# A change to a kernel

A Trainium2 kernel in raw Bass. Each change is traced through the code before it is run; then its result is given, and at the end why.

## The inputs

From the reference program:

~~~python
kernel_name = 'mk_decoder_postln_d1_seqx_r8_180b69'
~~~

The reference program's inputs, by name, type and shape:

~~~text
x: float32 [4, 256, 256]
ctx_2048: float32 [4, 256, 256]
L0_attn_W_K: float32 [16, 128, 256]
L0_attn_W_Q: float32 [16, 128, 256]
L0_attn_W_V: float32 [16, 128, 256]
L0_attn_W_O: float32 [256, 2048]
L0_xattn_q_w: float32 [256, 256]
L0_xattn_q_b: float32 [256]
L0_xattn_k_w: float32 [256, 256]
L0_xattn_k_b: float32 [256]
L0_xattn_v_w: float32 [256, 256]
L0_xattn_v_b: float32 [256]
L0_xattn_k_img_w: float32 [256, 256]
L0_xattn_k_img_b: float32 [256]
L0_xattn_v_img_w: float32 [256, 256]
L0_xattn_v_img_b: float32 [256]
L0_xattn_o_w: float32 [256, 256]
L0_xattn_o_b: float32 [256]
L0_xattn_norm_q_w: float32 [256]
L0_xattn_norm_k_w: float32 [256]
L0_xattn_norm_k_img_w: float32 [256]
L0_ffn_gate_w: float32 [256, 8]
L0_ffn_gate_b: float32 [8]
L0_ffn_w1: float32 [8, 256, 1024]
L0_ffn_b1: float32 [8, 1024]
L0_ffn_w2: float32 [8, 1024, 256]
L0_ffn_b2: float32 [8, 256]
~~~

## The kernel

This version passes the check below. Parts that the changes do not touch are left out, as marked.

~~~python
import concourse.bass as bass
from concourse import mybir
from contextlib import ExitStack
def build_decoder_layer(nc, xT_d, x_d, w_attn_d, ctxT_d, w_x_d, qb_d, kb_d, vb_d, ob_d, nq_d, nk_d,
                        gate_w_d, gate_b_d, w1_d, b1_d, w2_d, b2_d, xs_d, ys_d, out_d):
    f32 = mybir.dt.float32
    f32r = mybir.dt.float32r
    bf16 = mybir.dt.bfloat16
    u32 = mybir.dt.uint32
    i32 = mybir.dt.int32
    ALU = mybir.AluOpType
    ACT = mybir.ActivationFunctionType
    AX = mybir.AxisListType
    P = 128
    D = 256
    DC = D // P
    B = x_d.shape[1] // 2
    TT = x_d.shape[1]
    N = TT * P
    S = N // B
# ... lines 21 to 24 left out
    XH = 16
    XD = D // XH
    ITEMS = XH * B
    E = w1_d.shape[0]
    F = w1_d.shape[3]
    FC = F // P
# ... lines 31 to 39 left out
    CAP = N
    EARLY = 2
    ctx = ExitStack()
    with ctx:
        def sem(name):
            return ctx.enter_context(nc.semaphore(name))
# ... lines 46 to 48 left out
        ident = sb(ctx, "ident", [P, P])
# ... lines 50 to 65 left out
        ctxT = sb(ctx, "ctxT", [P, DC, N])
        w_x = sb(ctx, "w_x", [P, 4, DC, D])
        rows_bc = sb(ctx, "rows_bc", [P, 5, D])
        vb_col = sb(ctx, "vb_col", [P, DC])
        w1 = [sb(ctx, f"w1_{i}", [P, DC, F]) for i in range(2)]
        w2 = [sb(ctx, f"w2_{i}", [P, FC, D]) for i in range(2)]
        b1 = sb(ctx, "b1", [P, E, FC])
        gate_w = sb(ctx, "gate_w", [P, DC, E])
# ... lines 74 to 86 left out
        before = sb(ctx, "before", [P, P], bf16)
# ... lines 88 to 103 left out
        xT_raw = sb(s1, "xT_raw", [P, DC, N])
        xT_hi = sb(s1, "xT_hi", [P, DC, N], f32r)
        xT_lo = sb(s1, "xT_lo", [P, DC, N], f32r)
# ... lines 107 to 127 left out
        XK1 = sb(s2, "XK1", [P, XH // 2, S], f32r)
        xT1 = sb(s2, "xT1", [P, DC, N])
        q_tok = sb(s2, "q_tok", [P, TT, D])
        stack_q = [sb(s2, f"stack_q{i}", [P, XH, 4 * XD], f32r) for i in range(2)]
        QS = [sb(s2, f"QS{i}", [P, XH // 2, S], f32r) for i in range(3)]
        XK2 = sb(s2, "XK2", [P, XH // 2, S], f32r)
        xPT = [sb(s2, f"xPT{i}", [P, 2, S]) for i in range(8)]
        xz = [sb(s2, f"xz{i}", [P, DC, S]) for i in range(2)]
        zt = [sb(s2, f"zt{i}", [P, S]) for i in range(2)]
        z_tok = [sb(s2, f"z_tok{i}", [P, S]) for i in range(2)]
        xnmax = [sb(s2, f"xnmax{i}", [P, 16]) for i in range(2)]
        xnmT = [sb(s2, f"xnmT{i}", [P, P], f32r) for i in range(2)]
# ... lines 140 to 142 left out
        XK0 = sb(s2, "XK0", [P, XH // 2, S], f32r)
# ... lines 144 to 160 left out
        xgT = sb(s3, "xgT", [P, DC, P])
# ... lines 162 to 167 left out
        bank = [ctx.enter_context(nc.psum_tensor(f"bank{i}", [P, 512], f32)) for i in range(8)]
        ps_qk = bank[0:2]
        ps_s = bank[2:4]
        ps_t = bank[4]
        ps_v = bank[5]
# ... lines 173 to 175 left out
        ps_xt = bank[6:8]
        ps_pv = bank[4]
        ps_m = bank[4]
# ... lines 179 to 182 left out
        names = """x_in0 x_in1 acc_in wqk_in0 wqk_in1 wv_in wo_in misc_in
# ... lines 184 to 186 left out
            pv_done zhi_ready zlo_ready o_done o_added chain
            x1_ready xt_done xt_evac
            xk_done xv_done k_ready k_ss v_ready q_done q_ready q_ss
            pool_step krs_ready stats_ready rstd_ready weights_ready ln_stats ln_rstd qrs_ready kst_ready qst_ready stk_done stk_evac_act stk_evac_dve const_ready padded v_ones
            xs_done xmax_ready xm_done xm_evac xm_in xst_done xexp_done xpv_done z_evac zt_done z_ready zb_done xz_evac
            xo_done xbias_ready xo_added
            x2_ready x2t_done x2t_evac g_in g_done sub_ready gexp_done sel_ready rank_done slots_ready cum_ready
            xs_written xgs_in w_in0 w_in1 b2_in xg_in xgt_done xgt_ready h_done h_gelu h_hi_ready h_split w2_hi_ready w2_split y_done y_evac y_stored
            ylo_in yhi_in0 yhi_in1 yhi_in2 yhi_in3 yhi_in4 yhi_in5 yhi_in6 yhi_in7 var_ready root_ready factors_ready out_ready out_written""".split()
        s = {n: sem(n) for n in names}
        block = ctx.enter_context(nc.Block())
        def pairs_loop(eng, body):
            body(0, first_pair=True)
            with eng.Fori(1, PAIRS - 1) as p:
                body(p)
            body(PAIRS - 1, last_pair=True)
        ROUNDS = [(0, TT - 4), (TT - 4, TT - 2), (TT - 2, TT)]
# ... lines 204 to 212 stand in the diff
        def is_last(p):
            return isinstance(p, int) and p == PAIRS - 1
        def head_of(p, st):
            return LAST_ORDER[st] if is_last(p) else (st // B, st % B)
        def o_order(p, st, first_pair):
            if st < 3:
                return [] if first_pair else [(p - 1, 2 + 2 * st), (p - 1, 3 + 2 * st)]
            if is_last(p):
                return [(p, 0), (p, 1)] if st == 5 else [(p, 2), (p, 3)] if st == 6 else []
            return [(p, 0), (p, 1)] if st == 7 else []
        def z_needed(p, t):
            return 8 * p + (3, 4, 7, 8)[t // 2] if is_last(p) else 8 * p + 5 + t // 2
        def stack_parts(u, normed):
            k = u // 2 % 2
            parts = (stack_k, stack_q)[k][u % 2]
            if k == 1:
                hi = parts[:, :, 0:2 * XD].rearrange("p h (a d) -> p h a d", a=2)
# ... lines 230 to 239 left out
        def _(sp):
# ... lines 241 to 257 left out
            for n, row in enumerate((qb_d, kb_d, ob_d, nq_d, nk_d)):
                sp.dma_start(rows_bc[:, n, :], row.partition_broadcast(P)).then_inc(s["misc_in"], 16)
# ... lines 260 to 272 left out
                sp.dma_start(ys_d[bass.ds((p + 1) * N, N), :].rearrange("(a b) d -> a (b d)", a=P),
                             w1[0][:, :, :].rearrange("p c f -> p (c f)")).then_inc(s["slots_zeroed"], 16)
                sp.wait_ge(s["wqk_split"], 2 * p + 4)
                sp.dma_start(w_raw[:, 1, :], w_attn_d[bass.ds(p + 2, 1), :, 1, :]).then_inc(s["wqk_in1"], 16)
            with sp.Fori(0, PAIRS - 2) as p:
                next_parts(p)
            sp.wait_ge(s["wo_split"], PAIRS - 1)
            sp.dma_start(w_raw[:, 3, :], w_attn_d[PAIRS - 1, :, 3, :]).then_inc(s["wo_in"], 16)
            for d, e in [(xs_d, e) for e in range(PAIRS - 2, E)] + [(ys_d, e) for e in range(PAIRS - 1, E)]:
                sp.dma_start(d[e * N:(e + 1) * N, :].rearrange("(a b) d -> a (b d)", a=P),
                             w1[0][:, :, :].rearrange("p c f -> p (c f)")).then_inc(s["slots_zeroed"], 16)
            sp.wait_ge(s["slots_zeroed"], 16 * (2 * E - 1))
            sp.wait_ge(s["y_stored"], 16)
            for e in range(2):
                sp.dma_start(w1[e][:, :, :], w1_d[e]).then_inc(s[f"w_in{e}"], 16)
                sp.dma_start(w2[e][:, :, :], w2_d[e]).then_inc(s[f"w_in{e}"], 16)
            for u in range(ITEMS // UNIT):
# ... lines 290 to 299 stand in the diff
            sp.wait_ge(s["xst_done"], ITEMS)
            sp.wait_ge(s["xs_written"], 16 * 2 * ROUNDS[1][1])
            for e in range(EARLY):
                sp.dma_start(xg_s[:, e, :], xs_d[e * CAP:e * CAP + P, :]).then_inc(s["xgs_in"], 16)
            sp.wait_ge(s["cum_ready"], 1)
            sp.wait_ge(s["xs_written"], 16 * 2 * TT)
            lo = EARLY
            for e in range(E):
                skip = sp.value_load(first_i[0:1, e:e + 1], min_val=0, max_val=N // P - 1) if e < EARLY else 0
                hi = sp.value_load(cum_i[0:1, e:e + 1], min_val=EARLY + 1, max_val=EARLY + 3 * E)
                with sp.Fori(lo, hi) as i:
                    sp.wait_ge(s["xgt_done"], i + 1)
                    row = nc.s_assert_within((i - lo + skip) * P + e * CAP, e * CAP, (e + 1) * CAP - P,
                                             skip_runtime_bounds_check_because="an expert has at most CAP tokens")
                    sp.dma_start(xg[:, :], xs_d[bass.ds(row, P), :]).then_inc(s["xg_in"], 16)
                lo = hi
            sp.wait_ge(s["xgt_done"], lo + 1)
# ... lines 317 to 322 left out
        def _(pool):
# ... lines 324 to 329 left out
            g.memset(ident[:, :], 0.0).then_inc(s["zeroed"], 1)
# ... lines 331 to 333 left out
            g.affine_select(out=ident[:, :], in_=ident[:, :], compare_op=ALU.not_equal, fill=1.0,
                            base=0, pattern=[[-1, P]], channel_multiplier=1).then_inc(s["ident_ready"], 1)
            for at in (0, 256):
                g.affine_select(out=mask[:, at:at + P], in_=mask[:, at:at + P], compare_op=ALU.is_ge,
# ... lines 338 to 445 left out
            pool.wait_ge(s["xt_done"], TT)
            for t in range(TT):
                g.tensor_tensor(acc[:, t, :], acc[:, t, :], rows_bc[:, 2, :], ALU.add).then_inc(s["xbias_ready"], 1)
# ... lines 449 to 469 left out
            for e in range(E):
# ... lines 471 to 476 left out
                        g.indirect_dma_start(y_lo[:, t, :], None, ys_d,
                                             bass.IndirectOffsetOnAxis(ap=slot_i[:, t, 0:1], axis=0))\
                            .then_inc(s["ylo_in"], 16)
                with pool.Fori(lo, hi) as i:
                    pool.wait_ge(s["y_evac"], i + 2)
                    row = nc.s_assert_within((i - lo + skip) * P + e * CAP, e * CAP, (e + 1) * CAP - P,
                                             skip_runtime_bounds_check_because="an expert has at most CAP tokens")
                    g.dma_start(ys_d[bass.ds(row, P), :], ys[:, :]).then_inc(s["y_stored"], 16)
                lo = hi
            pool.wait_ge(s["y_stored"], lo * 16 + 16)
            pool.nop(nofuse=True)
            for t in range(TT):
                g.indirect_dma_start(y_hi[:, t, :], None, ys_d,
                                     bass.IndirectOffsetOnAxis(ap=slot_i[:, t, 1:2], axis=0)).then_inc(s[f"yhi_in{t}"], 16)
        def o_bank(p, t):
            return ps_v if is_last(p) and t in (5, 7) else ps_o
# ... lines 493 to 499 stand in the diff
            batch, m = n // 8, n % 8
            return (6 * batch + (m + 1 if m < 4 else 5 + (m - 4) // 2), 2 * batch + (0 if m < 5 else (m - 3) // 2))
        def on_act(n):
            return n % 8 < 4 or n % 2 == 0
        @block.tensor
        def _(pe):
            mm = nc.tensor.matmul
            def three(out, lh, ll, rh, rl, start, stop):
                mm(out, lh, rh, start=start, stop=False)
                mm(out, lh, rl, start=False, stop=False)
                return mm(out, ll, rh, start=False, stop=stop)
            def qk_unit(p, hh, u, fill=False):
                n = 8 * p + 4 * hh + u
                if u == 0:
                    pe.wait_ge(s["wqk_split"], 2 * p + hh + 1)
                if not (fill and u < 2):
                    pe.wait_ge(s["qk_evac"], n - 1)
                cols = slice(u // 2 * 512, u // 2 * 512 + 512)
                for c in range(DC):
                    a = u % 2 * 256 + c * P
                    last = three(ps_qk[u % 2][:, :], wqk_hi[hh][:, a:a + P], wqk_lo[hh][:, a:a + P],
                                 xT_hi[:, c, cols], xT_lo[:, c, cols], c == 0, c == DC - 1)
                last.then_inc(s["qk_done"], 1)
            def v_unit(p, t, fill=False):
# ... lines 524 to 527 left out
                for c in range(DC):
                    last = three(ps_v[:, 0:D], xT_hi[:, c, t * P:(t + 1) * P], xT_lo[:, c, t * P:(t + 1) * P],
                                 wv_hi[:, c * 256:(c + 1) * 256], wv_lo[:, c * 256:(c + 1) * 256],
                                 c == 0, c == DC - 1)
                last.then_inc(s["v_done"], 1)
            def scores(p, st, first_pair):
# ... lines 534 to 537 left out
                ps, q_, k_ = ps_s[st % 2], QT[hh], KT[hh]
                at = b * S
                mm(ps[:, 0:P], q_[:, at:at + P], k_[:, at:at + P], start=True, stop=True)
                mm(ps[:, P:P + S], q_[:, at + P:at + S], k_[:, at:at + S], start=True, stop=True)\
                    .then_inc(s["s_done"], 1)
            def transposes(i, buf, fill=False):
# ... lines 544 to 546 left out
                for k in range(3):
                    last = nc.tensor.transpose(ps_t[:, k * P:(k + 1) * P], Pr[buf][:, k * P:(k + 1) * P], ident[:, :])
                last.then_inc(s["pt_done"], 1)
            def pv(p, st, fill=False):
# ... lines 551 to 556 left out
                mm(ps_z[:, 0:S], V[:, 2 * b, hh * DH:(hh + 1) * DH], PT[st % 2][:, 0:S], start=True, stop=False)
                mm(ps_z[:, P:S], V[:, 2 * b + 1, hh * DH:(hh + 1) * DH], PT[st % 2][:, S:S + P],
# ... lines 559 to 574 left out
            def xk_unit(t):
# ... lines 576 to 579 left out
                for c in range(DC):
                    last = mm(ps_v[:, 0:D], ctxT[:, c, t * P:(t + 1) * P], w_x[:, 1, c, :],
                              start=c == 0, stop=c == DC - 1)
                last.then_inc(s["xk_done"], 1)
            def xv_unit(t):
# ... lines 585 to 587 left out
                for c in range(DC):
                    last = mm(ps_qk[t % 2][:, 0:D], ctxT[:, c, t * P:(t + 1) * P], w_x[:, 2, c, :],
                              start=c == 0, stop=c == DC - 1)
# ... lines 591 to 630 left out
            pe.wait_ge(s["ident_ready"], 7)
            pairs_loop(pe, attend)
            transposes(STEPS - 1, 1)
            def stack_half(n):
                u, q = n // 2, n % 2
                pe.wait_ge(s[("kst_ready", "qst_ready")[u // 2 % 2]], u // 4 * 2 + u % 2 + 1)
                if n < 2:
                    pe.wait_ge(s["v_ready"], TT)
                else:
                    pe.wait_ge(s["stk_evac_act"], stack_reads(n - 2)[0])
                    if n > 6:
                        pe.wait_ge(s["stk_evac_dve"], stack_reads(n - 2)[1])
                for hp in range(4 * q, 4 * q + 4):
                    last = nc.tensor.transpose(ps_stack[q][:, (hp % 4) * P:(hp % 4 + 1) * P],
                                               (stack_k, stack_q)[u // 2 % 2][u % 2][:, 2 * hp:2 * hp + 2, :]
                                               .rearrange("p a n -> p (a n)").bitcast(f32), ident[:, :])
                last.then_inc(s["stk_done"], 1)
# ... lines 648 to 660 stand in the diff
                    t = 2 * b + j
                    for c in range(DC):
                        last = mm(q_bank(b)[:, j * D:(j + 1) * D], xT1[:, c, t * P:(t + 1) * P], w_x[:, 0, c, :],
                                  start=c == 0, stop=c == DC - 1)
                last.then_inc(s["q_done"], 1)
            def x_scores(i):
                b, h = i // XH, i % XH
                if h == 0:
                    pe.wait_ge(s["stk_evac_act"], stack_reads(8 * b + 7)[0])
                    pe.wait_ge(s["stk_evac_dve"], stack_reads(8 * b + 7)[1])
                if i >= 2:
                    pe.wait_ge(s["xmax_ready"], i - 1)
                elif i == 0:
                    pe.wait_ge(s["xt_evac"], 4)
                for qt in range(2):
                    last = mm(ps_s[i % 2][:, qt * S:(qt + 1) * S], QS[b % 3][head_rows(h), h // 2, qt * P:(qt + 1) * P],
                              XK[b % 3][head_rows(h), h // 2, :], start=True, stop=True)
                last.then_inc(s["xs_done"], 1)
            def m_unit(u):
# ... lines 680 to 690 stand in the diff
                    pe.wait_ge(s["xm_in"], 32 * (j // UNIT + 1))
                if j >= 2:
                    pe.wait_ge(s["xexp_done"], j - 1)
                for kc in range(2):
                    last = mm(ps_xt[j % 2][:, kc * S:(kc + 1) * S], XK[b % 3][head_rows(h), h // 2, kc * P:(kc + 1) * P],
                              QS[b % 3][head_rows(h), h // 2, :], start=True, stop=True)
                last.then_inc(s["xst_done"], 1)
            def x_pv(g):
                b = g // 4
                if g == 0:
                    pe.wait_ge(s["v_ready"], TT)
                    pe.wait_ge(s["q_ready"], 2)
                else:
                    pe.wait_ge(s["z_evac"], g)
                pe.wait_ge(s["xm_evac"], min(ITEMS // UNIT, (GROUP * g + 9) // UNIT + 1))
                pe.wait_ge(s["xexp_done"], GROUP * (g + 1))
                for kc in range(2):
                    for i in range(GROUP):
                        h = g % 4 * GROUP + i
                        last = mm(ps_pv[32 * i:32 * i + 32, 0:S], Vd[b][:, kc, h, :], xPT[h % 8][:, kc, :],
                                  start=kc == 0, stop=kc == 1)
                last.then_inc(s["xpv_done"], 1)
            def z_transposes(g):
                pe.wait_ge(s["z_evac"], g + 1)
                if g == 0:
                    pe.wait_ge(s["q_ready"], B)
                elif g % 2 == 0:
                    pe.wait_ge(s["xz_evac"], g // 2)
                for qt in range(2):
                    at = qt * S + g % 2 * P
                    last = nc.tensor.transpose(ps_zt[:, at:at + P], zt[g % 2][:, qt * P:(qt + 1) * P], ident[:, :])
                last.then_inc(s["zt_done"], 1)
            def z_back(u):
                pe.wait_ge(s["z_ready"], u + 1)
                for qt in range(2):
                    last = nc.tensor.transpose(ps_zt[:, qt * P:(qt + 1) * P], z_tok[u % 2][:, qt * P:(qt + 1) * P],
                                               ident[:, :])
                last.then_inc(s["zb_done"], 1)
            def xo_unit(t):
                b = t // 2
# ... lines 731 to 736 stand in the diff
                for c in range(DC):
                    last = mm(ps_stack[t % 2][:, 0:D], xz[b % 2][:, c, (t % 2) * P:(t % 2 + 1) * P], w_x[:, 3, c, :],
                              start=c == 0, stop=c == DC - 1)
                last.then_inc(s["xo_done"], 1)
            def x2t_unit(v):
                pe.wait_ge(s["x2_ready"], 2 * v + 2)
                if v >= 2:
                    pe.wait_ge(s["x2t_evac"], v - 1)
                for t in (2 * v, 2 * v + 1):
                    for c in range(DC):
                        at = (t % 2 * DC + c) * P
                        last = nc.tensor.transpose(ps_stack[v % 2][:, at:at + P], acc[:, t, c * P:(c + 1) * P], ident[:, :])
                last.then_inc(s["x2t_done"], 1)
            def gate_unit(r):
                t0, t1 = ROUNDS[r]
                pe.wait_ge(s["x2t_evac"], t1 // 2)
                pe.wait_ge(s["g_in"], 16 * 3)
                if r >= 1:
                    pe.wait_ge(s["xmax_ready"], ITEMS)
                for t in range(t0, t1):
                    for c in range(DC):
                        last = mm(gate_bank(r)[:, t * E:(t + 1) * E], xT1[:, c, t * P:(t + 1) * P], gate_w[:, c, :],
                                  start=c == 0, stop=c == DC - 1)
                last.then_inc(s["g_done"], 1)
            def rank_unit(r):
                t0, t1 = ROUNDS[r]
                end = t1 + 1 if t1 == TT else t1
                pe.wait_ge(s["sel_ready"], r + 1)
                out = ps_rank[:, 0:(TT + 1) * E].rearrange("p (t e) -> p t e", e=E)
                mm(out[:, t0:end, :], before[:, :], sel[:, t0:end, :],
                   start=True, stop=False)
                for t in range(end - 1):
                    a = max(t + 1, t0)
                    last = mm(out[:, a:end, :], ones_bf[:, :], sel[:, t:t + 1, :].to_broadcast([P, end - a, E]),
                              start=False, stop=t == end - 2)
                last.then_inc(s["rank_done"], 1)
            def xg_transposes(i):
# ... lines 774 to 779 left out
                for c in range(DC):
                    last = nc.tensor.transpose(bank[4][:, c * P:(c + 1) * P], src[:, c * P:(c + 1) * P], ident[:, :])
                last.then_inc(s["xgt_done"], 1)
            def ffn_tile(e, i):
                pe.wait_ge(s[f"w_in{e % 2}"], 32 * (e // 2 + 1))
                pe.wait_ge(s["xgt_ready"], i + 1)
                for f in range(FC):
                    pe.wait_ge(s["h_gelu"], i * FC + f + FC - 3)
                    for c in range(DC):
                        last = mm(ps_h[f % 4][:, 0:P], w1[e % 2][:, c, f * P:(f + 1) * P], xgT[:, c, :],
                                  start=c == 0, stop=c == DC - 1)
# ... lines 791 to 794 left out
                for f in range(FC):
                    if f in H_PARTS:
                        pe.wait_ge(s["h_split"], i * NP + NP + 1 + H_PARTS.index(f))
# ... lines 798 to 803 left out
            o_unit(PAIRS - 1, 4)
            q_unit(0)
            o_unit(PAIRS - 1, 5)
            o_unit(PAIRS - 1, 6)
            o_unit(PAIRS - 1, 7)
            stack_half(0)
            stack_half(1)
            xt_unit(2)
            xt_unit(3)
            for n in range(2, 8):
                stack_half(n)
            for i in range(STEPS_X):
                j = i - LAG
                b, h = i // XH, i % XH
                if 0 <= j < ITEMS:
                    x_scores_t(j)
                if i < ITEMS:
# ... lines 821 to 828 stand in the diff
                    z_transposes((j - 7) // GROUP)
                if i == 1:
                    q_unit(1)
                if i in (9, 10):
                    xt_unit(2 * i - 14)
                    xt_unit(2 * i - 13)
                if i in (12, 14):
                    q_unit((i - 8) // 2)
                if i in XO_AT:
# ... lines 838 to 849 stand in the diff
            gate_unit(2)
            xg_transposes(0)
            rank_unit(2)
            for e in range(EARLY):
                ffn_tile(e, e)
            pe.wait_ge(s["cum_ready"], 1)
            lo = EARLY
            for e in range(E):
                hi = pe.value_load(cum_i[0:1, e:e + 1], min_val=EARLY + 1, max_val=EARLY + 3 * E)
                with pe.Fori(lo, hi) as i:
                    ffn_tile(e, i)
                lo = hi
        @block.scalar
        def _(act):
            A = nc.scalar.activation
            def qk_evac(p, hh, u):
                act.wait_ge(s["qk_done"], 8 * p + 4 * hh + u + 1)
                dst = (QT if u % 2 == 0 else KT)[hh][:, u // 2 * 512:u // 2 * 512 + 512]
                A(dst, ps_qk[u % 2][:, :], ACT.Copy, scale=1.0 if u % 2 == 0 else -SCALE).then_inc(s["qk_evac"], 1)
            def v_evac(p, t):
                act.wait_ge(s["v_done"], TT * p + t + 1)
                A(V[:, t, :], ps_v[:, 0:D], ACT.Copy).then_inc(s["v_evac"], 1)
            def z_high(p, st):
                hh, b = head_of(p, st)
                act.wait_ge(s["pv_done"], 8 * p + st + 1)
                A(z_hi[:, hh, b * S:(b + 1) * S], ps_z[:, 0:S], ACT.Copy).then_inc(s["zhi_ready"], 1)
            def exps(p, st, first_pair):
# ... lines 877 to 880 left out
                A(Pr[buf][:, 0:P], Sm[buf][:, 0:P], ACT.Exp, bias=nmax[buf][:, 0:1], scale=-1.0,
                  accum_out=rsum[buf][:, 0:1])
                A(Pr[buf][:, P:384], Sm[buf][:, P:384], ACT.Exp, bias=nmax[buf][:, 1:2], scale=-1.0,
                  accum_out=rsum[buf][:, 1:2]).then_inc(s["exp_done"], 1)
            def k_squares(t):
# ... lines 886 to 888 left out
                A(junk[:, :], k_tok[:, t, :], ACT.Square, accum_out=kss[:, t:t + 1]).then_inc(s["k_ss"], 1)
            def xv_evac(t):
# ... lines 891 to 893 left out
                A(Vd[t // 2][:, t % 2, :, 0:XD], ps_qk[t % 2][:, 0:D].rearrange("p (h d) -> p h d", h=XH), ACT.Copy)\
# ... lines 895 to 922 left out
            def stack_read(n):
                b, k, j, q = n // 8, n // 4 % 2, n // 2 % 2, n % 2
                cols = slice(j * P, (j + 1) * P)
                if not on_act(n):
                    return
                act.wait_ge(s["stk_done"], n + 1)
                A((XK, QS)[k][b % 3][:, 4 * q:4 * q + 4, cols], ps_stack[q][:, :].rearrange("p (a n) -> p a n", a=4),
                  ACT.Copy).then_inc(s["stk_evac_act"], 1)
            def q_squares(t):
                act.wait_ge(s["q_ready"], t // 2 + 1)
                if t >= 1:
                    act.wait_ge(s["q_ss"], t)
                else:
                    act.wait_ge(s["k_ss"], TT)
                A(junk[:, :], q_tok[:, t, :], ACT.Square, accum_out=qss[:, t:t + 1]).then_inc(s["q_ss"], 1)
            def q_root(a, z):
                act.wait_ge(s["q_ss"], z)
                A(qrs[:, a:z], qss[:, a:z], ACT.Sqrt, scale=1.0 / D / XSCALE ** 2, bias=eps_q[:, 0:1])\
# ... lines 941 to 953 stand in the diff
                    act.wait_ge(s["xpv_done"], (j - 8) // GROUP + 1)
                A(xPT[j % 8][:, :, :], ps_xt[j % 2][:, :].rearrange("p (a n) -> p a n", a=2), ACT.Exp)\
                    .then_inc(s["xexp_done"], 1)
            def z_evac(g):
                act.wait_ge(s["xpv_done"], g + 1)
                if g >= 2:
                    act.wait_ge(s["zt_done"], g - 1)
                A(zt[g % 2][:, :], ps_pv[:, 0:S], ACT.Copy).then_inc(s["z_evac"], 1)
            def xz_evac(u):
                b = u // 2
                act.wait_ge(s["zb_done"], u + 1)
                if b >= 2:
                    act.wait_ge(s["xo_done"], 2 * (b - 1))
                A(xz[b % 2][:, u % 2, :], ps_zt[:, 0:S], ACT.Identity, bias=vb_col[:, u % 2:u % 2 + 1])\
                    .then_inc(s["xz_evac"], 1)
            def x2t_evac(v):
                act.wait_ge(s["x2t_done"], v + 1)
                A(xT1[:, :, 2 * v * P:(2 * v + 2) * P].rearrange("p c (t n) -> p t c n", t=2),
                  ps_stack[v % 2][:, :].rearrange("p (t c n) -> p t c n", t=2, c=DC), ACT.Copy).then_inc(s["x2t_evac"], 1)
            def w2_high(e, a=0, z=FC):
                act.wait_ge(s[f"w_in{e % 2}"], 32 * (e // 2 + 1))
                for f in range(a, z, 2):
                    last = A(w2_hi[e % 2][:, f:f + 2, :], w2[e % 2][:, f:f + 2, :], ACT.Copy)
                if z == FC:
                    last.then_inc(s["w2_hi_ready"], 1)
            def gate_exp():
                act.wait_ge(s["sub_ready"], 1)
                A(probs[:, :, :], probs[:, :, :], ACT.Exp).then_inc(s["gexp_done"], 1)
            def norm_root(count, a, z):
                act.wait_ge(s["var_ready"], count)
                A(rstd[:, a:z], mv[:, a:z, 1], ACT.Sqrt, bias=eps_ln[:, 0:1]).then_inc(s["root_ready"], 1)
            xt_evac(0)
            xt_evac(1)
            z_high(PAIRS - 1, 7)
            norm_root(1, 2, 4)
            act.wait_ge(s["k_ss"], TT)
            A(krs[:, 4:TT], kss[:, 4:TT], ACT.Sqrt, scale=1.0 / D, bias=eps_rms[:, 0:1]).then_inc(s["root_ready"], 1)
            act.wait_ge(s["misc_in"], 16 * 8)
            q_squares(0)
            q_squares(1)
            q_root(0, 2)
            for n in range(2):
                stack_read(n)
            xt_evac(2)
            xt_evac(3)
            for n in range(2, 8):
                stack_read(n)
# ... lines 1001 to 1008 stand in the diff
                    x_exps(j)
                if i >= UNIT and i % UNIT == 1 and i <= ITEMS + 1:
                    m_evac(i // UNIT - 1)
                if i == 3:
                    q_squares(2)
                    q_squares(3)
                    q_root(2, 4)
                if i == 7:
# ... lines 1017 to 1034 stand in the diff
            gate_exp()
            act.wait_ge(s["g_in"], 16 * 3)
            def gelus(e, i):
                for f in range(FC):
                    act.wait_ge(s["h_done"], i * FC + f + 1)
                    if f in H_PARTS:
                        act.wait_ge(s["h_split"], i * NP + 1 + H_PARTS.index(f))
                    A(hT[:, f, :], ps_h[f % 4][:, 0:P], ACT.Gelu_apprx_tanh, bias=b1[:, e, f:f + 1])\
                        .then_inc(s["h_gelu"], 1)
            for e in range(EARLY):
                gelus(e, e)
            act.wait_ge(s["cum_ready"], 1)
            lo = EARLY
            for e in range(E):
                hi = act.value_load(cum_i[0:1, e:e + 1], min_val=EARLY + 1, max_val=EARLY + 3 * E)
                if 1 <= e < E - 1:
                    act.wait_ge(s["y_done"], lo + 1)
# ... lines 1052 to 1056 left out
                if EARLY <= e + 1 < E:
                    w2_high(e + 1)
                lo = hi
            for g in range(TT // 2):
                norm_root(4 + g, 2 * g, 2 * g + 2)
                act.wait_ge(s["factors_ready"], g + 1)
                for t in (2 * g, 2 * g + 1):
                    A(acc[:, t, :], acc[:, t, :], ACT.Identity, scale=rstd[:, t:t + 1], bias=shift[:, t:t + 1])\
                        .then_inc(s["out_ready"], 1)
        @block.vector
        def _(dve):
# ... lines 1068 to 1076 left out
            def split_x(half):
                cols = slice(half * 512, (half + 1) * 512)
                dve.wait_ge(s[f"x_in{half}"], 16)
                for c in range(DC):
# ... lines 1081 to 1086 left out
            def mask_max(p, st, first_pair):
# ... lines 1088 to 1092 left out
                for a, z in ((0, P), (P, 384)):
                    last = v.tensor_tensor_reduce(out=Sm[buf][:, a:z], in0=ps_s[buf][:, a:z], in1=mask[:, a:z],
# ... lines 1095 to 1108 left out
            def z_low(p, st):
                hh, b = head_of(p, st)
                dve.wait_ge(s["zhi_ready"], 8 * p + st + 1)
                cols = slice(b * S, (b + 1) * S)
                v.tensor_tensor(z_lo[:, hh, cols], ps_z[:, 0:S], z_hi[:, hh, cols].bitcast(f32), ALU.subtract)\
# ... lines 1114 to 1121 left out
            def k_add(t):
# ... lines 1123 to 1125 left out
                v.tensor_tensor(k_tok[:, t, :], ps_v[:, 0:D], rows_bc[:, 1, :], ALU.add).then_inc(s["k_ready"], 1)
# ... lines 1127 to 1181 left out
            def stack_read(n):
                b, k, j, q = n // 8, n // 4 % 2, n // 2 % 2, n % 2
                cols = slice(j * P, (j + 1) * P)
                if on_act(n):
                    return
                dve.wait_ge(s["stk_done"], n + 1)
                v.tensor_copy(QS[b % 3][:, 4 * q:4 * q + 4, cols],
                              ps_stack[q][:, :].rearrange("p (a n) -> p a n", a=4)).then_inc(s["stk_evac_dve"], 1)
            def row_stats(t):
                chained(v.bn_stats(stats[:, t, :], acc[:, t, :]))
                return v.bn_aggr(mv[:, t, :], stats[:, t, :])
            def norm_apply(t, ready):
                v.tensor_scalar(acc[:, t, :], acc[:, t, :], mv[:, t, 0:1], rstd[:, t:t + 1],
                                ALU.subtract, ALU.mult).then_inc(ready, 1)
            def q_add(b):
                dve.wait_ge(s["q_done"], b + 1)
                v.tensor_tensor(q_tok[:, 2 * b:2 * b + 2, :], q_bank(b)[:, :].rearrange("p (t d) -> p t d", t=2),
                                rows_bc[:, 0, :].unsqueeze(1).to_broadcast([P, 2, D]), ALU.add).then_inc(s["q_ready"], 1)
            def x_max(i):
                h, u = i % UNIT, i // UNIT
# ... lines 1202 to 1208 stand in the diff
                dve.wait_ge(s["zt_done"], 2 * u + 2)
                if u >= 2:
                    dve.wait_ge(s["zb_done"], u - 1)
                z = ps_zt[:, :].rearrange("p (n d) -> p n d", d=2 * XD)
                chained(v.reciprocal(z_rinv[:, :], z[:, :, XD]))
                v.tensor_tensor(z_tok[u % 2][:, :].rearrange("p (n d) -> p n d", d=XD), z[:, :, 0:XD],
                                z_rinv[:, :].unsqueeze(2).to_broadcast([P, 16, XD]), ALU.mult).then_inc(s["z_ready"], 1)
            def xo_add(t, stats_sem="chain"):
                dve.wait_ge(s["xo_done"], t + 1)
                dve.wait_ge(s["xbias_ready"], TT)
                v.tensor_tensor(acc[:, t, :], acc[:, t, :], ps_stack[t % 2][:, 0:D], ALU.add).then_inc(s["xo_added"], 1)
                dve.wait_ge(s["xo_added"], t + 1)
                if stats_sem == "chain":
                    chained(row_stats(t))
                else:
                    row_stats(t).then_inc(s[stats_sem], 1)
            def over_experts(a, t0, t1):
# ... lines 1226 to 1240 left out
            def gate_select(r):
                t0, t1 = ROUNDS[r]
                n = t1 - t0
                chained(v.tensor_copy(top_f[:, t0:t1, :], top_i[:, t0:t1, 0:2]))
                for k, oneh in enumerate((first, second)):
                    last = v.tensor_tensor(oneh[:, t0:t1, :], iota_e[:, :].unsqueeze(1).to_broadcast([P, n, E]),
                                           over_experts(top_f[:, t0:t1, k], t0, t1), ALU.is_equal)
                chained(last)
                v.tensor_tensor(sel[:, t0:t1, :], first[:, t0:t1, :], second[:, t0:t1, :], ALU.add)\
                    .then_inc(s["sel_ready"], 1)
# ... lines 1251 to 1292 left out
            def xgt_evac(count_done):
                dve.wait_ge(s["xgt_done"], count_done)
                v.tensor_copy(xgT[:, :, :], bank[4][:, 0:D].rearrange("p (c n) -> p c n", c=DC))\
# ... lines 1296 to 1335 left out
            z_low(PAIRS - 1, 6)
            rows_stats(2, 4, "var_ready")
            z_low(PAIRS - 1, 7)
            o_add(PAIRS - 1, 4)
            chained(inverse(rstd[:, 2:4], 1))
            norm_apply(2, s["x1_ready"])
            norm_apply(3, s["x1_ready"])
            q_add(0)
            o_add(PAIRS - 1, 5)
            inverse(krs[:, 4:TT], 2).then_inc(s["krs_ready"], 1)
            o_add(PAIRS - 1, 6)
            chained(inverse(qrs[:, 0:2], 3))
            stack_make(2)
            stack_make(3)
            o_add(PAIRS - 1, 7)
            for n in range(4, 8):
                stack_read(n)
# ... lines 1353 to 1360 stand in the diff
                    q_add(1)
                if i == 4:
                    inverse(qrs[:, 2:4], 4).then_inc(s["qrs_ready"], 1)
                if i in (1, 3):
                    row_stats((i + 7) // 2).then_inc(s["ln_stats"], 1)
                if i in (5, 6):
                    row_stats(i + 1).then_inc(s["var_ready"] if i == 6 else s["ln_stats"], 1)
                if i == 8:
                    chained(inverse(rstd[:, 4:TT], 5))
                if i in (8, 9):
                    norm_apply(2 * i - 12, s["x1_ready"])
                    norm_apply(2 * i - 11, s["x1_ready"])
                if i in (13, 15):
                    q_add((i - 9) // 2)
                if b + 1 < B and h - 1 in STACK_AT[b + 1]:
# ... lines 1376 to 1404 stand in the diff
            chained(inverse(rstd[:, TT - 2:TT], 6))
            norm_apply(TT - 2, s["x2_ready"])
            norm_apply(TT - 1, s["x2_ready"])
            w2_low(0)
            gate_logits(2)
            gate_shift()
            gate_index(2)
            gate_select(2)
            xgt_evac(2)
            slots(2)
            count_tiles()
            gate_weights()
            dve.wait_ge(s["b2_in"], 16)
            for e in range(EARLY):
                h_splits(e)
                xgt_evac(e + 3)
                if e == 0:
# ... lines 1422 to 1466 left out
    P = 128
# ... lines 1468 to 1511 left out
~~~

## The check

Each version is built for the chip and then run in the instruction-level simulator with its race detector on. The run must end, and the outputs must be finite and agree with the reference within bounds. A version can fail by a data race, a semaphore race, a deadlock, NaN or inf, wrong values, a read of memory that it has not written, or a refusal by the build. The simulator fills memory that was never written with NaN and refuses most reads of bytes that still belong to an earlier tile. The race detector takes semaphore waits and drains, with what follows from them, as order. Queue order serves between TensorE's matmuls and transposes, except in the row-tile case below; on another engine it does not order a compute instruction's write after an earlier compute instruction's read, whatever the distance. It also counts as data races, when nothing orders them, two engines on one PSUM bank and 32-partition quadrant, reads included; two matmuls from different row tiles of one tiling mode into one bank and quadrant; and two Pool instructions in which different Q7 cores both read or both write the same 16 partitions, the cores being counted from each operand's start partition. A wait on an engine's compute instruction covers its earlier compute instructions. Most reads of SBUF or PSUM bytes last written under another tensor's name are refused, padding included.

## Change 1, to the kernel above

~~~diff
--- before.py
+++ after.py
@@ -204,9 +204,10 @@
         H_PARTS = (0, 3, 6)
         NP = len(H_PARTS)
         STACK_AT = ((), (7, 8, 9, 10, 11, 12, 13, 14), (0, 1, 3, 5, 7, 9, 11, 13), (0, 1, 3, 5, 7, 9, 11, 13))
-        XO_AT = (47, 48, 52, 53, 68, 69, 85, 86)
-        LAG = 13
-        UNIT = 8
+        XO_AT = (47, 48, 49, 50, 64, 65, 81, 82)
+        LAG = 9
+        UNIT = 4
+        ZUNIT = 8
         GROUP = 4
         STEPS_X = XO_AT[-2]
         LAST_ORDER = ((0, 0), (0, 1), (1, 0), (1, 1), (0, 2), (0, 3), (1, 2), (1, 3))
@@ -290,10 +291,10 @@
                 sp.wait_ge(s["xm_evac"], u + 1)
                 for e in range(2):
                     at = e * 4 * XD + 3 * XD
-                    row = QS[u // 2 % 3][at:at + 1, u % 2 * 4:u % 2 * 4 + 4, :].rearrange("p a (q n) -> p (a q) n", q=2)
-                    sp.dma_start(row.bitcast(f32), xnmT[u % 2][e * 8:e * 8 + 8, :].bitcast(f32))\
+                    row = QS[u // 4 % 3][at:at + 1, u % 4 * 2:u % 4 * 2 + 2, :].rearrange("p a (q n) -> p (a q) n", q=2)
+                    sp.dma_start(row.bitcast(f32), xnmT[u % 2][e * 4:e * 4 + 4, :].bitcast(f32))\
                         .then_inc(s["xm_in"], 16)
-                if u == 5:
+                if u == 11:
                     sp.wait_ge(s["xst_done"], 2 * XH)
                     sp.dma_start(b2[:, :, :], b2_d.rearrange("e d -> (e d)").partition_broadcast(P)
                                  .rearrange("p (e d) -> p e d", e=E)).then_inc(s["b2_in"], 16)
@@ -493,7 +494,7 @@
         def gate_bank(r):
             return ps_stack[0] if r == 0 else ps_gate
         def xt_bank(t):
-            return (ps_s if t < 4 else ps_xt)[t % 2]
+            return ps_s[t % 2][:, 0:D] if t < 4 else ps_v[:, t % 2 * D:t % 2 * D + D]
         def q_bank(b):
             return ps_t if b < 2 else ps_v
         def stack_reads(n):
@@ -648,13 +649,13 @@
             def xt_unit(t):
                 pe.wait_ge(s["x1_ready"], t + 1)
                 if t % 4 >= 2:
-                    pe.wait_ge(s["xt_evac"], t - 1)
+                    pe.wait_ge(s["xt_evac"], t - 1 if t < 4 else 6)
                 for c in range(DC):
                     last = nc.tensor.transpose(xt_bank(t)[:, c * P:(c + 1) * P], acc[:, t, c * P:(c + 1) * P],
                                                ident[:, :])
                 last.then_inc(s["xt_done"], 1)
             def q_unit(b):
-                pe.wait_ge(s["xt_evac"], 2 * b + 2)
+                pe.wait_ge(s["xt_evac"], 2 * b + 2 if b < 2 else TT)
                 if b % 2 == 1:
                     pe.wait_ge(s["q_ready"], b)
                 for j in range(2):
@@ -680,11 +681,11 @@
                 pe.wait_ge(s["xmax_ready"], UNIT * u + UNIT)
                 if u >= 1:
                     pe.wait_ge(s["xm_evac"], u)
-                    if u >= 2:
-                        pe.wait_ge(s["z_evac"], 2 * u - 2)
+                    if u >= 3:
+                        pe.wait_ge(s["z_evac"], u - 2)
                 else:
                     pe.wait_ge(s["q_ready"], 2)
-                nc.tensor.transpose(ps_m[0:16, S:S + P], xnmax[u % 2][:, :], ident[:, :]).then_inc(s["xm_done"], 1)
+                nc.tensor.transpose(ps_m[0:8, S:S + P], xnmax[u % 2][:, 0:8], ident[:, :]).then_inc(s["xm_done"], 1)
             def x_scores_t(j):
                 b, h = j // XH, j % XH
                 if j % UNIT == 0:
@@ -731,6 +732,8 @@
                 pe.wait_ge(s["xz_evac"], 2 * b + 2)
                 pe.wait_ge(s["stk_evac_act"], stack_reads(8 * B - 1)[0])
                 pe.wait_ge(s["stk_evac_dve"], stack_reads(8 * B - 1)[1])
+                if b == 1:
+                    pe.wait_ge(s["xo_added"], t - 1)
                 if b >= 2:
                     pe.wait_ge(s["x2t_evac"], b)
                     pe.wait_ge(s["sel_ready"], 1)
@@ -821,8 +824,8 @@
                     x_scores(i)
                 if i >= UNIT and i % UNIT == 1 and i <= ITEMS + 1:
                     m_unit(i // UNIT - 1)
-                if j >= 13 and (j - 13) % UNIT == 0 and j - 13 < ITEMS:
-                    z_back((j - 13) // UNIT)
+                if j >= 13 and (j - 13) % ZUNIT == 0 and j - 13 < ITEMS:
+                    z_back((j - 13) // ZUNIT)
                 if j >= 5 and (j - 5) % GROUP == 0 and j - 5 < ITEMS:
                     x_pv((j - 5) // GROUP)
                 if j >= 7 and (j - 7) % GROUP == 0 and j - 7 < ITEMS:
@@ -838,12 +841,12 @@
                     xo_unit(XO_AT.index(i))
                 if b + 1 < B and h in STACK_AT[b + 1]:
                     stack_half(8 * (b + 1) + STACK_AT[b + 1].index(h))
-                if i in (57, 61, 73):
-                    x2t_unit((57, 61, 73).index(i))
-                if i in (63, 75):
-                    gate_unit((63, 75).index(i))
-                if i in (66, 78):
-                    rank_unit((66, 78).index(i))
+                if i in (55, 59, 69):
+                    x2t_unit((55, 59, 69).index(i))
+                if i in (61, 71):
+                    gate_unit((61, 71).index(i))
+                if i in (64, 74):
+                    rank_unit((64, 74).index(i))
             xo_unit(TT - 2)
             xo_unit(TT - 1)
             x2t_unit(TT // 2 - 1)
@@ -941,13 +944,17 @@
                     .then_inc(s["root_ready"], 1)
             def xt_evac(t):
                 act.wait_ge(s["xt_done"], t + 1)
-                A(xT1[:, :, t * P:(t + 1) * P], xt_bank(t)[:, 0:D].rearrange("p (c n) -> p c n", c=DC),
+                A(xT1[:, :, t * P:(t + 1) * P], xt_bank(t).rearrange("p (c n) -> p c n", c=DC),
                   ACT.Copy).then_inc(s["xt_evac"], 1)
+            def xt_evac_two(t):
+                act.wait_ge(s["xt_done"], t + 2)
+                A(xT1[:, :, t * P:(t + 2) * P].rearrange("p c (t n) -> p t c n", t=2),
+                  ps_v[:, :].rearrange("p (t c n) -> p t c n", t=2, c=DC), ACT.Copy).then_inc(s["xt_evac"], 2)
             def m_evac(u):
                 act.wait_ge(s["xm_done"], u + 1)
                 if u >= 2:
                     act.wait_ge(s["xm_in"], 32 * (u - 1))
-                A(xnmT[u % 2][0:16, :], ps_m[0:16, S:S + P], ACT.Copy).then_inc(s["xm_evac"], 1)
+                A(xnmT[u % 2][0:8, :], ps_m[0:8, S:S + P], ACT.Copy).then_inc(s["xm_evac"], 1)
             def x_exps(j):
                 act.wait_ge(s["xst_done"], j + 1)
                 if j >= 8:
@@ -1001,8 +1008,8 @@
             for i in range(STEPS_X):
                 j = i - LAG
                 b, h = i // XH, i % XH
-                if j >= 14 and (j - 14) % UNIT == 0 and j - 14 < ITEMS:
-                    xz_evac((j - 14) // UNIT)
+                if j >= 14 and (j - 14) % ZUNIT == 0 and j - 14 < ITEMS:
+                    xz_evac((j - 14) // ZUNIT)
                 if j >= 6 and (j - 6) % GROUP == 0 and j - 6 < ITEMS:
                     z_evac((j - 6) // GROUP)
                 if 0 <= j < ITEMS:
@@ -1017,18 +1024,17 @@
                     norm_root(2, 4, TT)
                     A(warm[:, :], eps_rms[:, :], ACT.Exp)
                 if i in (9, 10):
-                    xt_evac(2 * i - 14)
-                    xt_evac(2 * i - 13)
+                    xt_evac_two(2 * i - 14)
                 if i in (14, 16):
                     q_squares(i - 10)
                     q_squares(i - 9)
                 if b + 1 < B and h - 1 in STACK_AT[b + 1]:
                     stack_read(8 * (b + 1) + STACK_AT[b + 1].index(h - 1))
-                if i in (58, 62, 74):
-                    x2t_evac((58, 62, 74).index(i))
-                if i in (79, 83):
-                    w2_high(0, (i - 79), (i - 79) + 4)
-                if i == 83:
+                if i in (56, 60, 70):
+                    x2t_evac((56, 60, 70).index(i))
+                if i in (75, 79):
+                    w2_high(0, (i - 75), (i - 75) + 4)
+                if i == 79:
                     w2_high(1)
             norm_root(3, TT - 2, TT)
             x2t_evac(TT // 2 - 1)
@@ -1202,7 +1208,7 @@
                 dve.wait_ge(s["xs_done"], i + 1)
                 if h == 0 and u >= 2:
                     dve.wait_ge(s["xm_done"], u - 1)
-                at = h % 2 * 8 + h // 2 * 2
+                at = h % 2 * 4 + h // 2 * 2
                 v.tensor_reduce(xnmax[u % 2][:, at:at + 2], ps_s[i % 2][:, :].rearrange("p (a n) -> p a n", a=2), AX.X,
                                 ALU.max, negate=True).then_inc(s["xmax_ready"], 1)
             def z_normalise(u):
@@ -1353,8 +1359,8 @@
             for i in range(STEPS_X):
                 j = i - LAG
                 b, h = i // XH, i % XH
-                if j >= 12 and (j - 12) % UNIT == 0 and j - 12 < ITEMS:
-                    z_normalise((j - 12) // UNIT)
+                if j >= 12 and (j - 12) % ZUNIT == 0 and j - 12 < ITEMS:
+                    z_normalise((j - 12) // ZUNIT)
                 if i < ITEMS:
                     x_max(i)
                 if i == 2:
@@ -1376,29 +1382,29 @@
                     stack_read(8 * (b + 1) + STACK_AT[b + 1].index(h - 1))
                 if i - 1 in XO_AT:
                     xo_add(XO_AT.index(i - 1))
-                if i in (49, 54):
+                if i in (49, 51):
                     dve.sem_inc(s["stats_ready"], 1)
-                if i in (55, 56, 59, 60):
-                    tile = (55, 56, 59, 60).index(i)
+                if i in (53, 54, 57, 58):
+                    tile = (53, 54, 57, 58).index(i)
                     dve.wait_ge(s["rstd_ready"], tile // 2 + 1)
                     norm_apply(tile, s["x2_ready"])
-                if i == 64:
+                if i == 62:
                     gate_logits(0)
                     gate_index(0)
+                if i == 63:
+                    gate_select(0)
                 if i == 65:
-                    gate_select(0)
-                if i == 67:
                     slots(0)
-                if i == 70:
+                if i == 66:
                     root_two(4)
-                if i == 72:
+                if i == 68:
                     norm_apply(4, s["x2_ready"])
                     norm_apply(5, s["x2_ready"])
-                if i == 76:
+                if i == 72:
                     gate_logits(1)
                     gate_index(1)
                     gate_select(1)
-                if i == 79:
+                if i == 75:
                     slots(1)
             xo_add(TT - 2)
             xo_add(TT - 1, stats_sem="var_ready")
~~~

### Trace

1. The diff, in order.
- Constants: `XO_AT` moves, `LAG` 13 to 9, `UNIT` 8 to 4, new `ZUNIT = 8`; `STEPS_X` becomes 81.
- SP: the row DMA into `QS` carries 4 rows per parity; the `b2` load hangs on u == 11.
- `xt_bank`: t >= 4 moves from `ps_xt` (banks 6, 7) to halves of `ps_v` (bank 5).
- PE: new counts in `xt_unit`, `q_unit` and `m_unit`; `z_back` uses `ZUNIT`; `xo_unit` gains an `xo_added` wait; x2t, gate and rank steps move.
- ACT: `xt_evac_two` adds 2 to `xt_evac`; `m_evac` covers 8 rows; steps move.
- DVE: `xnmax` columns change; steps move.

2. Does the maxima layout still match? For h = 0..3, `at = h % 2 * 4 + h // 2 * 2` gives 0, 4, 2, 6, two columns each, so columns 0:8 are all written. The transpose reads `[:, 0:8]` and writes `ps_m[0:8, S:S + P]`. Row group e*4..e*4+3 holds (head pair, query tile). The destination is `QS[u // 4 % 3]`, pairs `u % 4 * 2` and the next, each split by q=2: 4 rows of 128. For u=0 that is batch 0, pairs 0 and 1; for u=5, batch 1, pairs 2 and 3; for u=15, batch 3, pairs 6 and 7. The layout agrees.

3. Do units arrive before use? `m_unit(u)` stands at i = 4u+5; `x_scores_t(4u)` at i = 4u+9 waits `xm_in >= 32(u+1)`. For u=0: i=5, then i=9 with 32. For u=15: i=65, then i=69 with 512. The guard `i <= ITEMS + 1` admits i=65.

Could increments of unit u+1 satisfy the wait of unit u? DMA completions arrive in parts, as the Trainium skill's DMA page warns about a shared semaphore. At i = 4u+9 PE runs `x_scores_t` first and `m_unit(u+1)` later in the same body, so unit u+1's DMAs follow the wait for unit u. No mixing. `xnmT[u%2]` is guarded by `xm_in >= 32(u-1)` and `xnmax` by `xm_done >= u-1`.

4. Bank 4 serves `ps_m`, `ps_pv` and early q. `x_pv(g)` stands at i = 4g+14, `z_evac(g)` at ACT i = 4g+15. Which x_pv precedes `m_unit(u)`? 4g+14 < 4u+5 gives g <= u-3, so the required `z_evac` is u-2, and the code waits exactly that from u=3. u=3: i=17, z_evac 1, g=0. u=15: i=65, z_evac 13, g=12 issued at 62.

In the other direction `x_pv(g)` waits `xm_evac` at `(4g + 9) // 4 + 1` = g+3. Units issued by i = 4g+14 are u <= g+2, so the count is g+3: 3 at g=0 (m_unit(2) at i=13), capped at 16 from g=13. No engine pair meets on the bank, and no needed evacuation stands later than its wait. `m_unit(0)` at i=5 waits `q_ready` 2, given by `q_add(1)` at DVE i=2.

5. Bank 5 for xt units. `xt_unit(4)` at i=9 needs `x1_ready` 5, signalled by DVE after `o_add(7)` and the k adds, so earlier DVE reads of `ps_v` are covered. Unit 5 uses the other 256 columns on the same engine. `xt_evac_two(4)` waits `xt_done` 6; `xt_unit(6)` waits `xt_evac` 6 (four singles plus one 2), and unit 7 follows. `xt_evac_two(6)` waits 8. `q_unit(2)` at i=12 waits TT = 8 before overwriting bank 5; `q_unit(3)` waits `q_ready` 3.

Is the double increment reachable? Thresholds past 4 are 6 and 8 only, and the steps are 4, 6, 8. The quick constraints in the Trainium skill's overview speak of compute increments of 1, which leaves a small doubt over the builder, but no printed line refuses 2. The 4-D patterns have the shape of `x2t_evac`.

`z_transposes(0)` now stands at i=16 and waits `q_ready` B; `q_add(3)` is at DVE i=15. If `ps_zt` is bank 5, that wait covers it.

6. Banks 6 and 7: `x_scores_t(0)` is now their first user after attention. The printed lines hide which attention tensors live there. Its `xm_in` wait follows `xmax_ready` 4, hence DVE past `o_add(7)` and `z_low(7)`, and `m_evac(0)`, hence ACT past `z_high(7)`. Earlier readers are finished. Later writes use `xexp_done >= j-1`.

7. Slot reuse. `x_exps(8)` at i=17 needs `xpv_done` 1, issued at i=14. QS[0] and XK[0] are rewritten for batch 3 from i=32, past `x_scores_t(15)` at i=24, with `stk_done` tying the copies to PE. The `b2` load at u=11 follows m_unit(11) at i=49, and waits `xst_done` 32, reached at i=40.

8. z units: `z_transposes` 7+4g, `z_normalise` 12+8u, `z_back` 13+8u and `xz_evac` 14+8u keep their j positions. The loop ends at j = 71 and the last `xz_evac(7)` is j = 70.

9. xo: `xz_evac(2b+1)` falls at i = 31+16b: 31, 47, 63, 79, against xo at 47/48, 49/50, 64/65 and after the loop. Now `xo_unit(2)` follows closely on bank `ps_stack[0]`: could it overwrite tile 0 before DVE reads it? `xo_added >= t - 1` gives 1 for t=2 and 2 for t=3; those adds stand at DVE i=48, 49. `xz_evac(4)` at i=55 waits `xo_done` 2 and `xz_evac(6)` waits 4. Closed.

10. Tail. Stats increments at 49 and 51 follow adds 1 and 3 in the body. Norms at 53, 54 feed x2t(0) at 55; 57, 58 feed x2t(1) at 59; evacuations 56, 60; gate 61; logits 62; select 63; xo_unit(4) at 64 waits `sel_ready` 1 and `x2t_evac` 2. `rank_unit(0)` at 64 might share a `ps_s` bank: `gate_select(0)` at DVE i=63 stands after `x_max(63)` in the body, so `sel_ready` covers that read. xo_add(5) and `root_two(4)` share i=66 in the right order; norm 68, x2t 69, evac 70, gate 71, logits 72, rank 74, slots 75. `rank_unit(1)` waits `sel_ready` 2, after `slots(0)`. `w2_high` keeps its j of 66 and 70, in slices 0:4 and 4:8.

11. Forecast. Pool lines and the SBUF overlays are left out, so they rest unproved; printed order-dependent sites carry matching waits. The riskiest new access is PE's `m_unit` on bank 4 against ACT's z read, closed by `pe.wait_ge(s["z_evac"], u - 2)`; next is xo_unit(2), closed by the added `xo_added` wait. A pass is expected.

Verdict before the run: it passes the check (chance of passing: 82 in 100).

### Result

The version passed the check. It also gave the right result on a Trainium2 chip.

## Why change 1 passed

A near version failed with a data race:

~~~text
PsumBankConflict: PSUM bank conflict (core 0): DVE READ(bank0) and the earlier PE WRITE(bank0) both use PSUM bank 0, partitions 0-31, and nothing orders them: the earlier instruction is PE instruction #2090 and engine DVE is only synchronized with PE instructions through #2079.
Prior Instruction I-3051 :  PE Matmult out=[dt.float32@bank0_set:[[512, 128], [1, 256]]] in=[dt.float32@w_x_set+1792:[[2048, 128], [1, 256]], dt.float32@xz1_set+256:[[512, 128], [1, 128]]] start_tensor_calc=False stop_tensor_calc=True tile_size=(128, 128) tile_position=(0, 0)  update:S[xo_done]++1
[cut]
~~~

From that version to this one:

~~~diff
--- before.py
+++ after.py
@@ -733,4 +733,6 @@
                 pe.wait_ge(s["stk_evac_act"], stack_reads(8 * B - 1)[0])
                 pe.wait_ge(s["stk_evac_dve"], stack_reads(8 * B - 1)[1])
+                if b == 1:
+                    pe.wait_ge(s["xo_added"], t - 1)
                 if b >= 2:
                     pe.wait_ge(s["x2t_evac"], b)
~~~

The tightest place is the reuse of `ps_stack[0]` and `ps_stack[1]`. `XO_AT` now puts `xo_unit(2)` at i=49 and `xo_unit(3)` at i=50, while the reads of tiles 0 and 1 are in `xo_add` at DVE i=48 and 49.

At i=49 both `x_scores(49)` and `m_unit(11)` wait only for `xmax_ready` 48, that is `x_max(47)`. `xo_add(0)` comes after `x_max(48)`. At i=50 the scores reach only `x_max(48)`, before `xo_add(1)`. The added `pe.wait_ge(s["xo_added"], t - 1)` demands 1 for t=2 and 2 for t=3; the increment sits on the `tensor_tensor` that reads the bank.

The near version lacks just these two lines. Its message names a PE write of bank 0 reading `xz1_set+256` and `w_x_set+1792` (3·512+256), updating `xo_done`: the c=1 matmul of an even tile using `xz[1]`, so t=2 or t=6. The added lines act only for b == 1, and with them the version passes, so it is t=2. The DVE read is then the one left open before it, `xo_add(0)`.

In the kernel before the change `xo_unit(2)` stood at i=52. `x_scores(51)` had already waited for `xmax_ready` 50, so DVE was past `xo_add(0)`.

The deciding rule is the stated check, and the message applies it: two engines on one PSUM bank and quadrant need an order. The Trainium skill's PSUM page has the same hazard on the chip.

The trace in hindsight. The forecast was right. Step 9 decided it: it asked whether `xo_unit(2)` overwrites tile 0 early and closed this with `xo_added` 1 and 2 against adds at i=48 and 49. It did not show that the `xmax_ready` waits fall short there.

Step 4's recount holds: at u=15 the z count is 13, and `xm_evac` is g+3, capped at 16 from g=13.

The result settles step 5's doubt whether the builder takes an increment of 2. Step 5's `ps_zt` bank, step 6's attention overlays, step 10's rank bank and the Pool lines rested on left-out lines; the checker found no fault in them.

To carry over. When a schedule change brings two uses of one PSUM bank closer together, recount which read the existing cross-engine waits really cover at the new step; a wait that covered it by distance can fall short.
